# A change to a kernel

A Trainium2 kernel in raw Bass. Each change is traced through the code before it is run; then its result is given, and at the end why.

## The inputs

The reference program's inputs, by name, type and shape:

~~~text
x: float32 [1, 256, 256]
ctx_768: float32 [1, 4096, 192]
mask_1x1xSxS2_bk0: bool [1, 1, 256, 4096]
L0_xattn_ln_gamma: float32 [256]
L0_xattn_ln_beta: float32 [256]
L0_xattn_Wq: float32 [256, 1024]
L0_xattn_Wkv: float32 [192, 2048]
L0_xattn_Wo: float32 [1024, 256]
L0_xattn_bo: float32 [256]
L0_attn_Wqkv_w: float32 [768, 256]
L0_attn_Wqkv_b: float32 [768]
L0_attn_proj: float32 [24, 16]
L0_attn_out_w: float32 [256, 256]
L0_attn_out_b: float32 [256]
L0_ffn_w_q: float32 [2048, 256]
L0_ffn_keys: float32 [8, 64, 2, 128]
L0_ffn_expert_down: float32 [4096, 256]
L0_ffn_expert_up: float32 [4096, 256]
L0_ffn_norm_w: float32 [256]
L1_xattn_Wq: float32 [256, 256]
L1_xattn_bq: float32 [256]
L1_xattn_Wk: float32 [192, 256]
L1_xattn_bk: float32 [256]
L1_xattn_Wv: float32 [192, 256]
L1_xattn_bv: float32 [256]
L1_attn_wq: float32 [256, 256]
L1_attn_bq: float32 [256]
L1_attn_wk: float32 [256, 256]
L1_attn_bk: float32 [256]
L1_attn_wv: float32 [256, 256]
L1_attn_bv: float32 [256]
L1_attn_wo: float32 [256, 256]
L1_attn_bo: float32 [256]
L1_ffn_W_gate_router: float32 [256, 8]
L1_ffn_expert_bias: float32 [8]
L1_ffn_Wg: float32 [8, 256, 192]
L1_ffn_Wu: float32 [8, 256, 192]
L1_ffn_Wd: float32 [8, 192, 256]
L1_ffn_Wg_s: float32 [256, 192]
L1_ffn_Wu_s: float32 [256, 192]
L1_ffn_Wd_s: float32 [192, 256]
~~~

## The kernel

This version passes the check below. Parts that the changes do not touch are left out, as marked.

~~~python
from contextlib import ExitStack
import numpy as np
import concourse.bass as bass
from concourse import mybir
ACT = mybir.ActivationFunctionType
ALU = mybir.AluOpType
AX = mybir.AxisListType
F32 = mybir.dt.float32
F32R = mybir.dt.float32r
BF16 = mybir.dt.bfloat16
U32 = mybir.dt.uint32
I32 = mybir.dt.int32
U8 = mybir.dt.uint8
P = 128
T = 256
TT = T // P
D = 256
# ... lines 18 to 20 left out
BLK = 512
NBLK = S2 // BLK
KT_PER = BLK // P
XH, XD = 16, 64
XP = XH // 2
# ... lines 26 to 30 left out
GS = 16
# ... lines 32 to 40 left out
class Chain:
    def __init__(self, eng, sem):
        self.eng, self.sem, self.n = eng, sem, 0
    def __call__(self, ins):
        self.n += 1
        ins.then_inc(self.sem, 1)
        self.eng.wait_ge(self.sem, self.n)
def build(nc, a, out):
    with ExitStack() as ctx:
# ... lines 50 to 53 left out
        def sem(name):
            return ctx.enter_context(nc.semaphore(name))
        bank = [ctx.enter_context(nc.psum_tensor(f"bank{i}", [P, 512], F32)) for i in range(8)]
        ident = sb("ident", [P, P])
# ... lines 58 to 80 left out
        keys = region_a[:, 0:4096].rearrange("p (m n) -> p m n", m=XP)
        v_blk = region_a[:, 4096:8192].rearrange("p (k n) -> p k n", k=KT_PER)
        wkv = region_a[:, 8192:12288].rearrange("p (c n) -> p c n", c=2)
        wq = region_a[:, 12288:14336].rearrange("p (c n) -> p c n", c=2)
        o_acc = region_g[:, 0:2048].rearrange("p (m n) -> p m n", m=XP)
        prob = region_g[:, 2048:4096].rearrange("p (b e k) -> p b e k", b=2, e=2)
# ... lines 87 to 92 left out
        alpha = region_u[:, 5248:7296].rearrange("p (m t e d) -> p m t e d", m=XP, t=TT, e=2)
        region_d = sb("region_d", [P, 8192])
        probT = region_d[:, 4096:8192].rearrange("p (b e k q) -> p b e k q", b=2, e=2, k=KT_PER)
# ... lines 96 to 209 left out
        nm_run = sb("nm_run", [P, XP, TT, 2])
        nm_blk = sb("nm_blk", [P, XP, TT, 2])
        nm_new = sb("nm_new", [P, XP, TT, 2])
        m_diff = sb("m_diff", [P, XP, TT, 2])
        l_blk = sb("l_blk", [P, XP, TT, 2])
        l_run = sb("l_run", [P, XP, TT, 2])
        x_in, ident_in, columns_in, weights_in, mask_in, small_in, wkv_in, wo_in = (
            sem(n) for n in ("x_in", "ident_in", "columns_in", "weights_in", "mask_in", "small_in", "wkv_in", "wo_in"))
        rows_in, bias_added = sem("rows_in"), sem("bias_added")
        ctx_landed = sem("ctx_landed")
        dve_step = sem("dve_step")
        consts_set = sem("consts_set")
        blocks_seen, blocks_counted, range_set = sem("blocks_seen"), sem("blocks_counted"), sem("range_set")
        xn_ready, xnT_psum, xnT_ready = sem("xn_ready"), sem("xnT_psum"), sem("xnT_ready")
        q_psum, q_ready = sem("q_psum"), sem("q_ready")
        bias_ready, kv_psum, k_ready, v_ready = (
            sem(n) for n in ("bias_ready", "kv_psum", "k_ready", "v_ready"))
        s_ready, nm_blk_ready, nm_ready, diff_ready, prob_ready, alpha_ready = (
# ... lines 228 to 234 stand in the diff
        stored = sem("stored")
        late_w_in, ctxT_in, ctx_rows_in, masks5_in, moe_in, moe_small_in = (
            sem(n) for n in ("late_w_in", "ctxT_in", "ctx_rows_in", "masks5_in", "moe_in", "moe_small_in"))
        q4_psum, q4_ready, qk4_psum, qk4_ready = (
            sem(n) for n in ("q4_psum", "q4_ready", "qk4_psum", "qk4_ready"))
        s4_psum, nm4_ready, diff4_ready, p4_ready, alpha4_ready, p4T_psum, p4T_ready0, p4T_ready1, o4_psum, o4_added = (
            sem(n) for n in ("s4_psum", "nm4_ready", "diff4_ready", "p4_ready", "alpha4_ready", "p4T_psum",
                             "p4T_ready0", "p4T_ready1", "o4_psum", "o4_added"))
        v5_ready = sem("v5_ready")
        o4_normed, o4T_psum, o4T_ready, ones4_set = (
            sem(n) for n in ("o4_normed", "o4T_psum", "o4T_ready", "ones4_set"))
        qkv5_psum, qkv5_ready, s5_psum, s5_ready, p5_ready, p5T_psum, p5T_ready, o5_psum = (
            sem(n) for n in ("qkv5_psum", "qkv5_ready", "s5_psum", "s5_ready", "p5_ready", "p5T_psum", "p5T_ready",
                             "o5_psum"))
        owner6_ready = sem("owner6_ready")
        router_psum, router_exp, w6_ready, w6T_psum, w6T_ready, gate_psum, up6_psum, silu_ready, h6_ready = (
            sem(n) for n in ("router_psum", "router_exp", "w6_ready", "w6T_psum", "w6T_ready", "gate_psum", "up6_psum",
                             "silu_ready", "h6_ready"))
        up_in = sem("up_in")
        sim_in, experts_in, wsim_psum, wsim_ready, iota_in = (
            sem(n) for n in ("sim_in", "experts_in", "wsim_psum", "wsim_ready", "iota_in"))
        sim_psum, down_psum, gelu_ready, chosen_ready, chosenT_psum = (
            sem(n) for n in ("sim_psum", "down_psum", "gelu_ready", "chosen_ready", "chosenT_psum"))
        hit_ready, hot_ready, mixw_psum, hidden_ready = (
            sem(n) for n in ("hit_ready", "hot_ready", "mixw_psum", "hidden_ready"))
        lin_in, norm_done = sem("lin_in"), sem("norm_done")
        qk2_psum, q2_ready, k2_ready, v2_psum, v2_ready = (
            sem(n) for n in ("qk2_psum", "q2_ready", "k2_ready", "v2_psum", "v2_ready"))
        fq_psum, fk_psum, k_maxed, k_stab_ready, fq_arg, fk_arg, fq_ready, fk_ready = (
            sem(n) for n in ("fq_psum", "fk_psum", "k_maxed", "k_stab_ready", "fq_arg", "fk_arg", "fq_ready", "fk_ready"))
        pvhT_ready, turned_psum = sem("pvhT_ready"), sem("turned_psum")
        s2_psum, s2_ready, p2_ready, p2T_psum, p2T_even, p2T_odd, pv2_psum = (
            sem(n) for n in ("s2_psum", "s2_ready", "p2_ready", "p2T_psum", "p2T_even", "p2T_odd", "pv2_psum"))
        fT_psum, fqT_ready, fkT_ready, mix_psum, mix_ready, hv_psum = (
            sem(n) for n in ("fT_psum", "fqT_ready", "fkT_ready", "mix_psum", "mix_ready", "hv_psum"))
        gap_ready, gap_exp, att_ready, attT_psum, attT_ready = (
            sem(n) for n in ("gap_ready", "gap_exp", "att_ready", "attT_psum", "attT_ready"))
        norms = [0]
        def refine_rstd(dve, step):
            step(nc.vector.reciprocal(rstd[:, :], root[:, :]))
            step(nc.vector.tensor_tensor(newton[:, :], var[:, :], rstd[:, :], ALU.mult))
            step(nc.vector.tensor_tensor(newton[:, :], newton[:, :], rstd[:, :], ALU.mult))
            step(nc.vector.tensor_scalar(newton[:, :], newton[:, :], -0.5, 1.5, ALU.mult, ALU.add))
            step(nc.vector.tensor_tensor(rstd[:, :], rstd[:, :], newton[:, :], ALU.mult))
        def take_root(act, nth):
            act.wait_ge(var_ready, nth)
            nc.scalar.activation(root[:, :], var[:, :], ACT.Sqrt).then_inc(root_ready, 1)
        def layer_norm(dve, step, src, dst, after):
# ... lines 283 to 288 left out
            nc.vector.tensor_scalar(var[:, :], mv[:, :, 1], *SCALE_AND_EPS[norms[0]], ALU.mult, ALU.add).then_inc(var_ready, 1)
# ... lines 290 to 292 left out
            for t in range(TT):
                ins = nc.vector.tensor_scalar(dst[:, t], src[:, t], mv[:, t, 0:1], rstd[:, t:t + 1],
                                              ALU.subtract, ALU.mult)
# ... lines 296 to 298 left out
        def turn_xn(pe, nth, into):
            pe.wait_ge(xn_ready, TT * nth)
            for c in range(DC):
                for t in range(TT):
                    mm = nc.tensor.transpose(into[c][:, t * P:(t + 1) * P],
                                             xn[:, t, c * P:(c + 1) * P], ident[:, :])
            mm.then_inc(xnT_psum, 1)
        def turn_and_project(pe, nth, src, banks, w, dst):
            pe.wait_ge(att_ready, nth)
            for c in range(DC):
                for t in range(TT):
                    mm = nc.tensor.transpose(banks[c][:, t * P:(t + 1) * P], src[:, t, c * P:(c + 1) * P], ident[:, :])
                mm.then_inc(attT_psum, 1)
            pe.wait_ge(attT_ready, 2 * nth)
            for t in range(TT):
                into = dst[:, t * D:(t + 1) * D]
                for c in range(DC):
# ... lines 316 to 321 stand in the diff
            sp.dma_start(x_res[:, :, :], a["x"].rearrange("(t p) d -> p t d", p=P)).then_inc(x_in, 16)
            sp.dma_start(ident[:, :], a["ident"]).then_inc(ident_in, 16)
            sp.dma_start(mask_w.bitcast(U32).rearrange("p (t w) -> p t w", t=TT),
                         a["mask"].rearrange("(t p) w -> p t w", p=P)).then_inc(mask_in, 16)
# ... lines 326 to 329 left out
            for k in range(2):
                own, cols = slice(64 * k, 64 * k + 64), slice(1024 * k, 1024 * k + 1024)
                sp.dma_start(wkv[own, 1, cols], a["Wkv"][P:CD, cols]).then_inc(wkv_in, 16)
            sp.wait_ge(range_set, 1)
            first = sp.value_load(rng_i[0:1, 0:1], min_val=0, max_val=NBLK - 1)
            n_blocks = sp.value_load(rng_i[0:1, 1:2], min_val=1, max_val=NBLK)
            def load_block(b):
                sp.dma_start(ctx_a[:, :], a["ctxT"][0:P, bass.ds(b * BLK, BLK)]).then_inc(ctx_landed, 16)
                for k in range(2):
                    sp.dma_start(ctx_b[64 * k:64 * k + 64, :], a["ctxT"][P:CD, bass.ds(b * BLK, BLK)]
                                 ).then_inc(ctx_landed, 16)
            load_block(within(first, NBLK - 1))
            sp.dma_start(rows[:, :], a["rows"].partition_broadcast(P)).then_inc(rows_in, 16)
            with sp.Fori(0, n_blocks) as i:
                sp.wait_ge(kv_psum, i * XP + XP)
# ... lines 345 to 387 left out
        def _(pe):
# ... lines 389 to 393 left out
            for m in range(8):
# ... lines 395 to 399 left out
                    mm.then_inc(q_psum, 1)
                if m == 1:
                    pe.wait_ge(blocks_seen, 1)
                    for t in range(TT):
# ... lines 404 to 413 stand in the diff
                nc.tensor.matmul(bank[2 * s][:, :], lhsT=wkv[:, 0, own], rhs=ctx_a[:, :], start=True, stop=False)
                nc.tensor.matmul(bank[2 * s + 1][:, :], lhsT=ctx_a[:, tile], rhs=wkv[:, 0, cols],
                                 start=True, stop=False)
                nc.tensor.matmul(bank[2 * s][:, :], lhsT=wkv[0:64, 1, own], rhs=ctx_b[0:64, :],
                                 start=False, stop=True)
                mm = nc.tensor.matmul(bank[2 * s + 1][:, :], lhsT=ctx_b[64:128, tile], rhs=wkv[64:128, 1, cols],
# ... lines 420 to 432 stand in the diff
                base32 = pe.snap(i * 32)
                base48 = pe.snap(i * 48)
                def scores(p, t):
# ... lines 436 to 499 stand in the diff
                        mm = nc.tensor.matmul(bank[p // 2][64 * e:64 * e + 64, p % 2 * T + t * P:p % 2 * T + (t + 1) * P],
                                              lhsT=l_blk[:, p, t, e:e + 1].to_broadcast([P, XD]), rhs=ident[:, :],
                                              start=True, stop=True)
                if p % 2:
# ... lines 504 to 539 left out
            def scores2(c):
                if c >= 1:
                    pe.wait_ge(mix_ready, 4 * c)
                for t in range(TT):
                    for g in range(4):
                        mm = nc.tensor.matmul(bank[4 + g][:, t * T:(t + 1) * T],
                                              lhsT=of_head(q2T, g, c, slice(t * P, (t + 1) * P)),
                                              rhs=of_head(k2T, g, c, slice(0, T)), start=True, stop=True)
# ... lines 548 to 563 left out
            def turn2(c, g):
# ... lines 565 to 568 left out
                for j in range(TT):
                    for t in range(TT):
                        mm = nc.tensor.transpose(bank[g % 2][:, (2 * j + t) * P:(2 * j + t + 1) * P],
                                                 p2[:, c % 2, g, t, j * P:(j + 1) * P], ident[:, :])
# ... lines 573 to 575 left out
            def values2(c):
# ... lines 577 to 580 left out
                for j in range(TT):
                    for g in range(4):
                        mm = nc.tensor.matmul(head_rows(c, g, slice(0, T)), lhsT=v2[:, j, 4 * c + g, :],
                                              rhs=p2T[c % 2][:, g, j * T:(j + 1) * T], start=j == 0, stop=j == TT - 1)
                mm.then_inc(pv2_psum, 1)
            def products(c):
                pe.wait_ge(s2_ready, 4 * c + 4)
                for j, cols in ((0, slice(0, T)), (1, slice(P, T))):
                    for g in range(4):
                        mm = nc.tensor.matmul(bank[4 + g][:, j * T:j * T + T - j * P],
                                              lhsT=of_head(fkT, g, c, slice(j * P, (j + 1) * P)),
# ... lines 592 to 594 left out
            def mixed_values(c):
                pe.wait_ge(mix_ready, 4 * (c + 1))
                for g in range(4):
                    nc.tensor.matmul(head_rows(c, g, slice(T, 2 * T)), lhsT=v2[:, 0, 4 * c + g, :],
                                     rhs=mixed[:, c % 2, g, 0:T], start=True, stop=False)
                for g in range(4):
                    mm = nc.tensor.matmul(head_rows(c, g, slice(T + P, 2 * T)), lhsT=v2[:, 1, 4 * c + g, :],
                                          rhs=mixed[:, c % 2, g, T:T + P], start=False, stop=True)
                mm.then_inc(hv_psum, 1)
            def turn_features(f, first):
                for c in range(4):
                    for t in range(TT):
                        mm = nc.tensor.transpose(bank[first + c // 2][:, (c % 2) * T + t * P:(c % 2) * T + (t + 1) * P],
                                                 f[:, t, 4 * c:4 * c + 4, :].rearrange("p h m -> p (h m)"), ident[:, :])
# ... lines 609 to 667 left out
            with pe.Fori(0, P // GS // 2) as i:
                two = pe.snap(i * 2)
                for g in range(2):
                    pe.wait_ge(hot_ready, two + (g + 1))
                    pe.wait_ge(hidden_ready, two + (g + 1))
                    for s in range(GS):
                        for w in range(3):
                            for t in range(TT):
                                own = slice(64 * t, 64 * t + 64)
# ... lines 677 to 707 left out
            def scores4(u):
# ... lines 709 to 711 left out
                for half in range(2):
                    dst = bank[2 * (u % 2) + half][:, :]
                    keys = slice(i * 1024 + half * 512, i * 1024 + half * 512 + 512)
# ... lines 715 to 745 left out
            for t in range(TT):
                mm = nc.tensor.transpose(bank[0][:, t * P:(t + 1) * P], o4[:, t, 0:P], ident[:, :])
            mm.then_inc(o4T_psum, 1)
            for t in range(TT):
                mm = nc.tensor.transpose(bank[1][0:CD - P, t * P:(t + 1) * P], o4[:, t, P:CD], ident[:, :])
# ... lines 751 to 778 left out
            for t in range(TT):
                pe.wait_ge(p5_ready, t + 1)
                for j in range(TT):
                    mm = nc.tensor.transpose(bank[0][:, (2 * t + j) * P:(2 * t + j + 1) * P], p5[:, t, j * P:(j + 1) * P],
                                             ident[:, :])
# ... lines 784 to 804 left out
            def gate_and_up(m):
# ... lines 806 to 815 left out
                if m == 0:
                    pe.wait_ge(w6_ready, 1)
                    for t in range(TT):
                        mm = nc.tensor.transpose(bank[2][0:MOE + 1, t * P:(t + 1) * P], r6[:, 5, t, :], ident[:, :])
# ... lines 820 to 840 left out
        def _(act):
# ... lines 842 to 844 left out
            for c in range(DC):
                nc.scalar.activation(xnT[:, c, :], bank[c][:, 0:T], ACT.Identity, bias=column("L0_xattn_ln_beta", c),
                                     scale=column("L0_xattn_ln_gamma", c)).then_inc(xnT_ready, 1)
            for j in range(4):
# ... lines 849 to 870 stand in the diff
                                             accum_out=l_blk[:, p, t, e:e + 1]).then_inc(prob_ready, 1)
# ... lines 872 to 895 stand in the diff
                nc.scalar.copy(w_sim[:, k // 2, (k % 2) * 512:(k % 2 + 1) * 512], bank[(3, 2, 6, 7)[k]][:, :]
                               ).then_inc(wsim_ready, 1)
            act.wait_ge(xnT_psum, 2)
            nc.scalar.copy(xnT[:, 0, :], bank[0][:, 0:T]).then_inc(xnT_ready, 1)
# ... lines 900 to 909 left out
            def copy_features(nth, first, fT, ready):
                for k in range(2):
                    act.wait_ge(fT_psum, nth + k)
# ... lines 913 to 915 left out
            def exps2(c, g):
                h = 4 * c + g
                act.wait_ge(s2_ready, h + 1)
                for t in range(TT):
                    own = p2[:, c % 2, g, t, :]
                    ins = nc.scalar.activation(own, own, ACT.Exp, scale=-1.0, bias=nm2[:, t, h:h + 1],
                                               accum_out=sum2[:, t, h:h + 1])
                ins.then_inc(p2_ready, 1)
            def copy_p2T(c, g):
# ... lines 925 to 927 left out
                nc.scalar.copy(p2T[c % 2][:, g, :], bank[0][:, :]).then_inc(p2T_even, 1)
            def copy_values(c):
                act.wait_ge(hv_psum, c + 1)
                nc.scalar.copy(pvhT[:, c], bank[2 + c % 2][:, :].rearrange("p (w n) -> p w n", w=2)
                               ).then_inc(pvhT_ready, 1)
# ... lines 933 to 938 left out
            for c in range(1, 4):
# ... lines 940 to 942 left out
                if c >= 2:
                    copy_values(c - 2)
# ... lines 945 to 948 left out
            copy_values(2)
            act.wait_ge(gap_ready, 1)
            nc.scalar.activation(stat[:, 1], stat[:, 0], ACT.Exp, scale=-1.0).then_inc(gap_exp, 1)
            copy_values(3)
            act.wait_ge(attT_psum, 1)
            nc.scalar.copy(attT[:, 0, :], bank[0][:, 0:T]).then_inc(attT_ready, 1)
# ... lines 955 to 965 left out
            nc.scalar.copy(xnT[:, 0, :], bank[0][:, 0:T]).then_inc(xnT_ready, 1)
            act.wait_ge(qk4_psum, 1)
            nc.scalar.copy(qk_a, bank[3][:, 0:T]).then_inc(qk4_ready, 1)
# ... lines 969 to 979 left out
            def copy_p4T(u):
# ... lines 981 to 983 left out
                nc.scalar.copy(p4T[:, u % 2, 0:512], bank[4][:, :]).then_inc(p4T_ready0, 1)
# ... lines 985 to 990 left out
            nc.scalar.copy(o4T_a, bank[0][:, 0:T]).then_inc(o4T_ready, 1)
            take_root(act, 5)
            act.wait_ge(xnT_psum, 5)
            nc.scalar.copy(xnT[:, 0, :], bank[0][:, 0:T]).then_inc(xnT_ready, 1)
# ... lines 995 to 1003 left out
            nc.scalar.copy(attT[:, 0, :], bank[2][:, 0:T]).then_inc(attT_ready, 1)
            take_root(act, 6)
            act.wait_ge(xnT_psum, 6)
            nc.scalar.copy(xnT[:, 0, :], bank[0][:, 0:T]).then_inc(xnT_ready, 1)
# ... lines 1008 to 1015 left out
                nc.scalar.activation(silu6[0:n, m % 2, :], bank[3 + m % 2][0:n, 0:T], ACT.Silu).then_inc(silu_ready, 1)
        @block.vector
        def _(dve):
            step = Chain(dve, dve_step)
# ... lines 1020 to 1025 stand in the diff
                nc.vector.tensor_tensor(x_res[:, :, :], x_res[:, :, :], row(name), ALU.add).then_inc(bias_added, 1)
            def find_blocks():
                dve.wait_ge(mask_in, 16)
                step(nc.vector.tensor_reduce(seen[:, :, :],
                                             mask_w.bitcast(U32).rearrange("p (t b w) -> p t b w", t=TT, b=NBLK),
                                             AX.X, ALU.max))
                nc.vector.tensor_scalar(seen[:, :, :], seen[:, :, :], 1.0, None, ALU.min).then_inc(blocks_seen, 1)
            def find_range():
# ... lines 1034 to 1038 left out
                step(nc.vector.tensor_tensor(ends.rearrange("p (k b) -> p k b", k=2),
                                             counted.unsqueeze(1).to_broadcast([1, 2, NBLK]),
                                             blk_ends[:, :].rearrange("p (k b) -> p k b", k=2), ALU.mult))
                step(nc.vector.tensor_reduce(both, ends.rearrange("p (k b) -> p k b", k=2), AX.X, ALU.min))
                step(nc.vector.tensor_scalar(begin, both[:, 0:1], float(NBLK), float(NBLK - 1), ALU.add, ALU.min))
                step(nc.vector.tensor_tensor(minus_n, begin, both[:, 1:2], ALU.add))
                step(nc.vector.tensor_scalar(rng[:, 3 * NBLK + 4:3 * NBLK + 5], minus_n, -1.0, 1.0, ALU.mult, ALU.max))
                nc.vector.tensor_copy(rng_i[:, 0:1], begin)
                nc.vector.tensor_copy(rng_i[:, 1:2], rng[:, 3 * NBLK + 4:3 * NBLK + 5]).then_inc(range_set, 1)
            layer_norm(dve, step, x_res, xn, after=xn_ready)
            find_blocks()
            find_range()
# ... lines 1051 to 1067 stand in the diff
                base32 = dve.snap(i * 32)
                at = within(first + i, NBLK - 1) * BLK
                nc.vector.tensor_scalar(bias_h[:, :, :], mask_b[:, :, bass.ds(at, BLK)], -1.0, -MASKED,
# ... lines 1071 to 1077 stand in the diff
                        ins = nc.vector.tensor_tensor_reduce(bank[2 * s + e][:, :], bank[2 * s + e][:, :],
                                                             bias_h[:, t, :], -1.0, 3e38, ALU.add, ALU.min,
                                                             accum_out=nm_blk[:, p, t, e:e + 1])
                    ins.then_inc(nm_blk_ready, 1)
                    dve.wait_ge(nm_blk_ready, base16 + (u + 1))
                    nc.vector.tensor_tensor(nm_new[:, p, t, :], nm_blk[:, p, t, :], nm_run[:, p, t, :],
                                            ALU.min).then_inc(nm_ready, 1)
# ... lines 1085 to 1129 stand in the diff
                                        bank[j][:, :].rearrange("p (m q) -> p m q", m=2), ALU.mult
                                        ).then_inc(oT_ready, 1)
            dve.wait_ge(rows_in, 16)
            add_bias("L0_xattn_bo")
            dve.wait_ge(y_psum, 1)
            dve.wait_ge(bias_added, 1)
            for t in range(TT):
                ins = nc.vector.tensor_tensor(x_res[:, t], x_res[:, t], bank[4 + t][:, 0:D], ALU.add)
# ... lines 1138 to 1144 left out
            step(nc.vector.tensor_scalar(qk_bias[:, 0:8], qk_bias[:, 0:8], 0.5, None, ALU.mult))
            dve.wait_ge(xnT_psum, 2)
            nc.vector.tensor_copy(xnT[:, 1, :], bank[1][:, 0:T]).then_inc(xnT_ready, 1)
            for m in range(4):
                dve.wait_ge(qk2_psum, 1 + m // 2)
                nc.vector.tensor_scalar(q2T[:, m, :], bank[2 + m // 2][:, (m % 2) * T:(m % 2 + 1) * T], 0.5,
                                        qk_bias[:, m:m + 1], ALU.mult, ALU.add).then_inc(q2_ready, 1)
            dve.wait_ge(q2_ready, 4)
            nc.vector.tensor_tensor(q2sq, q2T, q2T, ALU.mult).then_inc(q2_ready, 1)
            dve.wait_ge(v2_psum, 1)
            nc.vector.tensor_tensor(v2[:, :, :, 0:16], bank[0][:, :].rearrange("p (t h d) -> p t h d", t=TT, h=LH),
                                    row("L0_attn_v_b").rearrange("p t (h d) -> p t h d", h=LH), ALU.add
# ... lines 1157 to 1160 left out
            def maxima2(c, g):
# ... lines 1162 to 1165 left out
                for t in range(TT):
                    ins = nc.vector.tensor_tensor_reduce(p2[:, c % 2, g, t, :], bank[4 + g][:, t * T:(t + 1) * T],
                                                         band[:, t, :], -1.0, 3e38, ALU.add, ALU.min,
# ... lines 1169 to 1175 left out
            def mix(c):
                if c >= 2:
                    dve.wait_ge(hv_psum, c - 1)
                for g in range(4):
                    dve.wait_ge(mix_psum, 4 * c + g + 1)
                    nc.vector.tensor_tensor(mixed[:, c % 2, g, :], bank[4 + g][:, 0:T + P], mixT, ALU.mult
# ... lines 1182 to 1210 left out
            step(nc.vector.tensor_tensor(stat[:, 0], nm2[:, :, :], q_ls[:, :, :], ALU.add))
            for t in range(TT):
                ins = nc.vector.tensor_tensor(stat[:, 0, t], stat[:, 0, t], k_stab[:, :], ALU.add)
# ... lines 1214 to 1216 left out
            nc.vector.tensor_tensor(stat[:, 1], stat[:, 1], sum2[:, :, :], ALU.mult)
# ... lines 1218 to 1223 left out
            for t in range(TT):
                nc.vector.tensor_tensor(att[:, t], by_head(4 + t)[:, :, 0:16], per_head(3, t), ALU.mult)
# ... lines 1226 to 1228 left out
            step(nc.vector.tensor_tensor(stat[:, 2], stat[:, 2], stat[:, 1], ALU.add))
            step(nc.vector.reciprocal(stat[:, 2], stat[:, 2]))
            for t in range(TT):
                ins = nc.vector.tensor_tensor(lin[:, t], by_head(6 + t)[:, :, 0:16], per_head(2, t), ALU.mult)
            step(ins)
            for t in range(TT):
                ins = nc.vector.tensor_tensor(att[:, t], att[:, t], lin[:, t], ALU.add)
# ... lines 1236 to 1240 left out
            nc.vector.tensor_tensor(x_res[:, :, :], x_res[:, :, :],
                                    bank[2][:, :].rearrange("p (t d) -> p t d", t=TT), ALU.add).then_inc(x_ready, 1)
# ... lines 1243 to 1280 left out
            for k in range(2):
                for t in range(TT):
                    step(nc.vector.tensor_tensor(pick, rank[:, k, t, :].unsqueeze(2).to_broadcast([P, 64, 8]),
                                                 iota[:, 0:8].unsqueeze(1).to_broadcast([P, 64, 8]), ALU.is_equal))
                    keys = top_f[:, t].rearrange("p (h s) k -> p h s k", s=2)[:, :, k, :]
# ... lines 1286 to 1314 left out
            def weigh(g, n, at):
                dve.wait_ge(mixw_psum, n + n)
                for t in range(TT):
                    own = hidden[:, :, bass.ds(at + t * P, GS)]
# ... lines 1319 to 1333 left out
            nc.vector.tensor_tensor(x_res[:, :, :], x_res[:, :, :],
                                    bank[6][:, :].rearrange("p (t d) -> p t d", t=TT), ALU.add).then_inc(x_ready, 1)
# ... lines 1336 to 1344 left out
            for m in range(DC):
                nc.vector.tensor_scalar(q4T[:, m, :], bank[2][:, m * T:(m + 1) * T], column("L1_xattn_bq", m), None,
                                        ALU.add).then_inc(q4_ready, 1)
# ... lines 1348 to 1368 left out
            def add_values4(u):
# ... lines 1370 to 1372 left out
                nc.vector.scalar_tensor_tensor(o4[:, t, :], o4[:, t, :], alpha4[:, u:u + 1], bank[6 + u % 2][:, 0:CD],
                                               ALU.mult, ALU.add).then_inc(o4_added, 1)
            def add_sums4(u):
                t = u % TT
                dve.wait_ge(alpha4_ready, u + 1)
                step(nc.vector.scalar_tensor_tensor(l4[:, t:t + 1], l4[:, t:t + 1], alpha4[:, u:u + 1],
                                                    sum4[:, u, 0:1], ALU.mult, ALU.add))
                step(nc.vector.tensor_tensor(l4[:, t:t + 1], l4[:, t:t + 1], sum4[:, u, 1:2], ALU.add))
# ... lines 1381 to 1391 left out
            for t in range(TT):
                nc.vector.tensor_scalar(o4[:, t, :], o4[:, t, :], l4[:, t:t + 1], None, ALU.mult).then_inc(o4_normed, 1)
# ... lines 1394 to 1396 left out
            nc.vector.tensor_tensor(x_res[:, :, :], x_res[:, :, :],
                                    bank[2][:, :].rearrange("p (t d) -> p t d", t=TT), ALU.add).then_inc(x_ready, 1)
# ... lines 1399 to 1403 left out
            for m in range(DC):
                nc.vector.tensor_scalar(q5T[:, m, :], bank[3][:, m * T:(m + 1) * T], column("L1_attn_bq", m),
                                        D ** -0.5, ALU.add, ALU.mult).then_inc(qkv5_ready, 1)
            dve.wait_ge(qkv5_psum, 3)
            nc.vector.tensor_tensor(v5, bank[5][:, :].rearrange("p (t n) -> p t n", t=TT), row("L1_attn_bv"), ALU.add
                                    ).then_inc(v5_ready, 1)
            dve.wait_ge(masks5_in, 32)
            for t in range(TT):
                dve.wait_ge(s5_psum, t + 1)
                step(nc.vector.tensor_tensor(s5[:, t], bank[6 + t][:, 0:T], keep5[:, t], ALU.mult))
                nc.vector.tensor_tensor_reduce(s5[:, t], s5[:, t], fill5[:, t], -1.0, 3e38, ALU.add, ALU.min,
# ... lines 1415 to 1420 left out
            for t in range(TT):
                ins = nc.vector.tensor_scalar(att_flat[:, t], bank[1][:, t * D:(t + 1) * D], l4[:, t:t + 1], None, ALU.mult)
# ... lines 1423 to 1427 left out
            nc.vector.tensor_tensor(x_res[:, :, :], x_res[:, :, :],
                                    bank[4][:, :].rearrange("p (t d) -> p t d", t=TT), ALU.add).then_inc(x_ready, 1)
# ... lines 1430 to 1432 left out
            step(nc.vector.tensor_scalar(w6T[0:OWNERS, :], ones[0:OWNERS, 0:1].to_broadcast([OWNERS, T]), 0.0, None,
                                         ALU.mult))
# ... lines 1435 to 1439 left out
            step(nc.vector.tensor_scalar(score, score, 1.0, None, ALU.add))
            step(nc.vector.reciprocal(score, score))
            step(nc.vector.tensor_tensor(biased, score, ebias6.unsqueeze(1).to_broadcast([P, TT, MOE]), ALU.add))
# ... lines 1443 to 1452 left out
            for t in range(TT):
                ins = nc.vector.scalar_tensor_tensor(chosen1[:, t], iota6, best2[:, t, 1:2], chosen1[:, t],
                                                     ALU.is_equal, ALU.add)
            step(ins)
            step(nc.vector.tensor_tensor(chosen1, chosen1, score, ALU.mult))
            step(nc.vector.tensor_reduce(r6_s[:, :], chosen1, AX.X, ALU.add))
            step(nc.vector.tensor_scalar(r6_s[:, :], r6_s[:, :], 1e-20, None, ALU.add))
            step(nc.vector.reciprocal(r6_s[:, :], r6_s[:, :]))
            for t in range(TT):
                ins = nc.vector.tensor_scalar(weight[:, t], chosen1[:, t], r6_s[:, t:t + 1], None, ALU.mult)
# ... lines 1463 to 1468 left out
            for m in range(FT):
# ... lines 1470 to 1472 left out
                step(nc.vector.tensor_tensor(h6[0:n, m, :], bank[5 + m % 2][0:n, 0:T], silu6[0:n, m % 2, :], ALU.mult))
                nc.vector.tensor_tensor(h6[0:n, m, :], bank[5 + m % 2][0:n, T:2 * T], h6[0:n, m, :], ALU.mult
                                        ).then_inc(h6_ready, 1)
            dve.wait_ge(y_psum, 6)
            for t in range(TT):
                ins = nc.vector.tensor_tensor(x_res[:, t], x_res[:, t], bank[(7, 0)[t]][:, 0:D], ALU.add)
# ... lines 1479 to 1484 stand in the diff
            pool.wait_ge(down_psum, ET // 2)
            nc.gpsimd.memset(ctxT_b[CD - P:CD - P + 1], 1.0).then_inc(ones4_set, 1)
            pool.wait_ge(moe_small_in, 64)
            nc.gpsimd.tensor_copy(owner6_r[0:OWNERS, :], owner6).then_inc(owner6_ready, 1)
def by_tile(m):
    return m.astype(np.float32).reshape(TT, P, T).transpose(1, 0, 2).reshape(P, -1)
def laid_out(i):
# ... lines 1492 to 1504 left out
    a = {
# ... lines 1506 to 1531 left out
        "ident": np.eye(P, dtype=np.float32),
# ... lines 1533 to 1547 left out
~~~

## The check

Each version is built for the chip and then run in the instruction-level simulator with its race detector on. The run must end, and the outputs must be finite and agree with the reference within bounds. A version can fail by a data race, a semaphore race, a deadlock, NaN or inf, wrong values, a read of memory that it has not written, or a refusal by the build. The simulator fills memory that was never written with NaN and refuses most reads of bytes that still belong to an earlier tile.

## Change 1, to the kernel above

~~~diff
--- before.py
+++ after.py
@@ -228,7 +228,7 @@
             sem(n) for n in ("s_ready", "nm_blk_ready", "nm_ready", "diff_ready", "prob_ready", "alpha_ready"))
         pT_psum, pT_even, pT_odd, o_psum, o_scaled, o_added = (
             sem(n) for n in ("pT_psum", "pT_even", "pT_odd", "o_psum", "o_scaled", "o_added"))
-        l_scaled, run_kept = sem("l_scaled"), sem("run_kept")
+        l_scaled, l_added, run_kept = sem("l_scaled"), sem("l_added"), sem("run_kept")
         l_ready, recip_psum = sem("l_ready"), sem("recip_psum")
         oT_ready, y_psum, x_ready = sem("oT_ready"), sem("y_psum"), sem("x_ready")
         var_ready, root_ready = sem("var_ready"), sem("root_ready")
@@ -316,6 +316,11 @@
                     mm = nc.tensor.matmul(into, lhsT=attT[:, c, t * P:(t + 1) * P], rhs=w[:, c, :],
                                           start=c == 0, stop=c == DC - 1)
             mm.then_inc(y_psum, 1)
+        USERS = [("kv", 0), ("kv", 1)]
+        for p in range(XP):
+            USERS += [(p, 0), (p, 1)] + ([("kv", p + 2)] if p + 2 < XP else [])
+        def slot_of(*user):
+            return USERS.index(user) % 2
         block = ctx.enter_context(nc.Block())
         @block.sync
         def _(sp):
@@ -404,10 +409,8 @@
                         mm = nc.tensor.matmul(bank[2][0:1, 0:NBLK], lhsT=ones[:, 0:1], rhs=seen[:, t, :],
                                               start=t == 0, stop=t == TT - 1)
                     mm.then_inc(blocks_counted, 1)
-            def slot_of(p, t):
-                return t if p == XP - 1 else (p + t) % 2
             def keys_and_values(p):
-                own, s = slice(p * P, (p + 1) * P), p % 2
+                own, s = slice(p * P, (p + 1) * P), slot_of("kv", p)
                 half, k = p // KT_PER, p % KT_PER
                 cols = slice(1024 + half * 512, 1024 + half * 512 + 512)
                 tile = slice(k * P, (k + 1) * P)
@@ -420,13 +423,36 @@
                                       start=False, stop=True)
                 mm.then_inc(kv_psum, 1)
             pe.wait_ge(wkv_in, 48)
-            pe.wait_ge(ctx_landed, 48)
             pe.wait_ge(blocks_counted, 1)
-            keys_and_values(0)
             pe.wait_ge(range_set, 1)
-            keys_and_values(1)
             n_blocks = pe.value_load(rng_i[0:1, 1:2], min_val=1, max_val=NBLK)
             pe.wait_ge(q_ready, 4)
+            def turn(p, t, base16, base32):
+                u = 2 * p + t
+                for e in range(2):
+                    pe.wait_ge(prob_ready, base32 + (2 * u + e + 3))
+                    pe.wait_ge((pT_even, pT_odd)[e], base16 + (u + 2))
+                    for k in range(KT_PER):
+                        mm = nc.tensor.transpose(bank[4 + e][:, k * P:(k + 1) * P],
+                                                 prob[:, u % 2, e, k * P:(k + 1) * P], ident[:, :])
+                    mm.then_inc(pT_psum, 1)
+            def values(p, base8, base16):
+                m, into = p % XP, bank[6 + (p + 1) % 2]
+                pe.wait_ge(o_added, base8 + (p + 2))
+                pe.wait_ge(alpha_ready, base16 + (2 * p + 4))
+                for t in range(TT):
+                    nc.tensor.transpose(into[:, T + t * P:T + (t + 1) * P],
+                                        alpha[:, m, t].rearrange("p e d -> p (e d)"), ident[:, :])
+                if p >= 0:
+                    pe.wait_ge(v_ready, base8 + (KT_PER if p < KT_PER else XP))
+                pe.wait_ge(pT_even, base16 + (2 * p + 4))
+                pe.wait_ge(pT_odd, base16 + (2 * p + 4))
+                for k in range(KT_PER):
+                    for e in range(2):
+                        mm = nc.tensor.matmul(into[64 * e:64 * e + 64, 0:T],
+                                              lhsT=v_blk[:, k, (2 * m + e) * XD:(2 * m + e + 1) * XD],
+                                              rhs=probT[:, m % 2, e, k, :], start=k == 0, stop=k == KT_PER - 1)
+                mm.then_inc(o_psum, 1)
             with pe.Fori(0, n_blocks) as i:
                 base8 = pe.snap(i * 8)
                 base16 = pe.snap(i * 16)
@@ -436,64 +462,38 @@
                     s = slot_of(p, t)
                     pe.wait_ge(k_ready, base8 + (p + 1))
                     if p == XP - 1:
-                        pe.wait_ge(prob_ready, base32 + (4 * (p - 1) + 2 * t + 2))
-                    elif t == 1 or p == 0:
+                        pe.wait_ge(prob_ready, base32 + (2 * (2 * p + t - 2) + 4))
+                    elif p == 0 or t == 1:
                         pe.wait_ge(k_ready, base8 + (p + t + 1))
                         pe.wait_ge(v_ready, base8 + (p + t + 1))
                     else:
-                        pe.wait_ge(prob_ready, base32 + 4 * p)
+                        pe.wait_ge(prob_ready, base32 + (4 * p + 2))
                     for e in range(2):
                         own = slice(64 * e, 64 * e + 64)
                         mm = nc.tensor.matmul(bank[2 * s + e][:, :], lhsT=qT[own, p, t * P:(t + 1) * P],
                                               rhs=keys[own, p, :], start=True, stop=True)
                     mm.then_inc(s_ready, 1)
-                def turn(p, t):
-                    u = 2 * p + t
-                    for e in range(2):
-                        pe.wait_ge(prob_ready, base32 + (2 * u + e + 1))
-                        if u >= 1:
-                            pe.wait_ge((pT_even, pT_odd)[e], base16 + u)
-                        for k in range(KT_PER):
-                            mm = nc.tensor.transpose(bank[4 + e][:, k * P:(k + 1) * P],
-                                                     prob[:, u % 2, e, k * P:(k + 1) * P], ident[:, :])
-                        mm.then_inc(pT_psum, 1)
-                def values(p):
-                    pe.wait_ge(o_added, base8 + (p + 1))
-                    pe.wait_ge(alpha_ready, base16 + (2 * p + 2))
-                    for t in range(TT):
-                        nc.tensor.transpose(bank[6 + p % 2][:, T + t * P:T + (t + 1) * P],
-                                            alpha[:, p, t].rearrange("p e d -> p (e d)"), ident[:, :])
-                    pe.wait_ge(v_ready, base8 + (KT_PER if p < KT_PER else XP))
-                    pe.wait_ge(pT_even, base16 + (2 * p + 2))
-                    pe.wait_ge(pT_odd, base16 + (2 * p + 2))
-                    for k in range(KT_PER):
-                        for e in range(2):
-                            mm = nc.tensor.matmul(bank[6 + p % 2][64 * e:64 * e + 64, 0:T],
-                                                  lhsT=v_blk[:, k, (2 * p + e) * XD:(2 * p + e + 1) * XD],
-                                                  rhs=probT[:, p % 2, e, k, :], start=k == 0, stop=k == KT_PER - 1)
-                    mm.then_inc(o_psum, 1)
+                pe.wait_ge(ctx_landed, base48 + 48)
+                keys_and_values(0)
+                turn(-1, 1, base16, base32)
+                keys_and_values(1)
                 for p in range(XP):
                     scores(p, 0)
+                    if p == 0:
+                        values(-1, base8, base16)
+                    else:
+                        turn(p - 1, 1, base16, base32)
+                    scores(p, 1)
                     if p >= 1:
-                        turn(p - 1, 1)
-                    if p >= 2:
-                        values(p - 2)
-                    scores(p, 1)
-                    turn(p, 0)
+                        values(p - 1, base8, base16)
+                    turn(p, 0, base16, base32)
                     if p + 2 < XP:
-                        pe.wait_ge(prob_ready, base32 + (4 * p + 2))
                         keys_and_values(p + 2)
-                pe.wait_ge(ctx_landed, base48 + 96)
-                pe.wait_ge(prob_ready, base32 + 30)
-                keys_and_values(0)
-                values(XP - 2)
-                turn(XP - 1, 1)
-                pe.wait_ge(prob_ready, base32 + 32)
-                keys_and_values(1)
-                values(XP - 1)
+            turn(-1, 1, n_blocks * 16, n_blocks * 32)
+            values(-1, n_blocks * 8, n_blocks * 16)
             pe.wait_ge(l_ready, 1)
-            pe.wait_ge(k_ready, n_blocks * XP + 2)
-            pe.wait_ge(v_ready, n_blocks * XP + 2)
+            pe.wait_ge(k_ready, n_blocks * XP)
+            pe.wait_ge(v_ready, n_blocks * XP)
             for p in range(XP):
                 for t in range(TT):
                     for e in range(2):
@@ -849,22 +849,26 @@
                 act.wait_ge(q_psum, j + 1)
                 nc.scalar.activation(qT[:, 2 * j:2 * j + 2, :], bank[4 + j][:, :].rearrange("p (m q) -> p m q", m=2),
                                      ACT.Copy, scale=XD ** -0.5).then_inc(q_ready, 1)
-            def copy_keys(p, n):
-                act.wait_ge(kv_psum, n)
-                nc.scalar.copy(keys[:, p, :], bank[2 * (p % 2)][:, :]).then_inc(k_ready, 1)
-            copy_keys(0, 1)
-            copy_keys(1, 2)
             act.wait_ge(range_set, 1)
             n_blocks = act.value_load(rng_i[0:1, 1:2], min_val=1, max_val=NBLK)
+            def turned_half(p, t, e, base32):
+                u = 2 * p + t
+                act.wait_ge(pT_psum, base32 + (2 * u + e + 3))
+                nc.scalar.copy(probT[:, p % XP % 2, e, :, t * P:(t + 1) * P],
+                               bank[4 + e][:, :].rearrange("p (k q) -> p k q", k=KT_PER)
+                               ).then_inc((pT_even, pT_odd)[e], 1)
             with act.Fori(0, n_blocks) as i:
                 base8 = act.snap(i * 8)
                 base16 = act.snap(i * 16)
                 base32 = act.snap(i * 32)
+                def copy_keys(p):
+                    act.wait_ge(kv_psum, base8 + (p + 1))
+                    nc.scalar.copy(keys[:, p, :], bank[2 * slot_of("kv", p)][:, :]).then_inc(k_ready, 1)
                 def exps(p, t):
-                    u, s = 2 * p + t, t if p == XP - 1 else (p + t) % 2
+                    u, s = 2 * p + t, slot_of(p, t)
                     act.wait_ge(nm_ready, base16 + (u + 1))
                     if u >= 2:
-                        act.wait_ge(pT_psum, base32 + 2 * (u - 1))
+                        act.wait_ge(pT_psum, base32 + 2 * u)
                     for e in range(2):
                         nc.scalar.activation(prob[:, u % 2, e, :], bank[2 * s + e][:, :], ACT.Exp,
                                              scale=-1.0, bias=nm_new[:, p, t, e:e + 1],
@@ -872,24 +876,21 @@
                     act.wait_ge(diff_ready, base16 + (u + 1))
                     nc.scalar.activation(alpha[:, p, t], m_diff[:, p, t, :].unsqueeze(2).to_broadcast([P, 2, XD]), ACT.Exp
                                          ).then_inc(alpha_ready, 1)
-                def copy_pT(p, t):
-                    u = 2 * p + t
-                    act.wait_ge(pT_psum, base32 + (2 * u + 1))
-                    if t == 0:
-                        act.wait_ge(o_added, base8 + (p + 1))
-                    nc.scalar.copy(probT[:, p % 2, 0, :, t * P:(t + 1) * P],
-                                   bank[4][:, :].rearrange("p (k q) -> p k q", k=KT_PER)).then_inc(pT_even, 1)
+                copy_keys(0)
+                for e in range(2):
+                    turned_half(-1, 1, e, base32)
+                copy_keys(1)
                 for p in range(XP):
+                    if p >= 1:
+                        for e in range(2):
+                            turned_half(p - 1, 1, e, base32)
                     exps(p, 0)
-                    if p >= 1:
-                        copy_pT(p - 1, 1)
                     exps(p, 1)
-                    copy_pT(p, 0)
+                    turned_half(p, 0, 0, base32)
                     if p + 2 < XP:
-                        copy_keys(p + 2, base8 + (p + 3))
-                copy_keys(0, base8 + 9)
-                copy_pT(XP - 1, 1)
-                copy_keys(1, base8 + 10)
+                        copy_keys(p + 2)
+            for e in range(2):
+                turned_half(-1, 1, e, n_blocks * 32)
             take_root(act, 2)
             for k in range(4):
                 act.wait_ge(wsim_psum, k + 1)
@@ -1020,6 +1021,7 @@
             nc.vector.memset(ones[:, :], 1.0).then_inc(consts_set, 1)
             nc.vector.memset(nm_run[:, :, :, :], -2 * MASKED).then_inc(consts_set, 1)
             nc.vector.memset(l_run[:, :, :, :], 0.0)
+            nc.vector.memset(l_blk[:, XP - 1], 0.0)
             step(nc.vector.memset(o_acc, 0.0))
             dve.wait_ge(x_in, 16)
             def add_bias(name):
@@ -1051,17 +1053,22 @@
             step(nc.vector.tensor_reduce(any_q[:, :], seen[:, :, :], AX.X, ALU.max))
             step(nc.vector.reciprocal(is_row[:, :], any_q[:, :]))
             step(nc.vector.tensor_tensor(is_row[:, :], is_row[:, :], any_q[:, :], ALU.mult))
-            def copy_values(p, n):
-                dve.wait_ge(kv_psum, n)
-                nc.vector.tensor_copy(v_blk[:, p % KT_PER, p // KT_PER * 512:p // KT_PER * 512 + 512],
-                                      bank[2 * (p % 2) + 1][:, :]).then_inc(v_ready, 1)
             dve.wait_ge(range_set, 1)
             first = dve.value_load(rng_i[0:1, 0:1], min_val=0, max_val=NBLK - 1)
             n_blocks = dve.value_load(rng_i[0:1, 1:2], min_val=1, max_val=NBLK)
             mask_b = mask_w.bitcast(U8).rearrange("p (t k) -> p t k", t=TT)
             nc.vector.tensor_copy(any_q[:, :], any_q[:, :]).then_inc(o_added, 2)
-            copy_values(0, 1)
-            copy_values(1, 2)
+            def add_values(p, base8, base16):
+                m, nth, turned = p % XP, base8 + (p + 2), bank[6 + (p + 1) % 2]
+                dve.wait_ge(alpha_ready, base16 + (2 * p + 4))
+                nc.vector.tensor_tensor(l_run[:, m], l_run[:, m], alpha[:, m, :, :, 0], ALU.mult).then_inc(l_scaled, 1)
+                dve.wait_ge(l_scaled, nth)
+                nc.vector.tensor_tensor(l_run[:, m], l_run[:, m], l_blk[:, m], ALU.add).then_inc(l_added, 1)
+                dve.wait_ge(o_psum, nth)
+                nc.vector.tensor_tensor(o_acc[:, m, :], o_acc[:, m, :], turned[:, T:2 * T], ALU.mult
+                                        ).then_inc(o_scaled, 1)
+                dve.wait_ge(o_scaled, nth)
+                nc.vector.tensor_tensor(o_acc[:, m, :], o_acc[:, m, :], turned[:, 0:T], ALU.add).then_inc(o_added, 1)
             with dve.Fori(0, n_blocks) as i:
                 base8 = dve.snap(i * 8)
                 base16 = dve.snap(i * 16)
@@ -1071,7 +1078,7 @@
                                         ALU.add, ALU.mult).then_inc(bias_ready, 1)
                 dve.wait_ge(bias_ready, i + 1)
                 def maxima(p, t):
-                    u, s = 2 * p + t, t if p == XP - 1 else (p + t) % 2
+                    u, s = 2 * p + t, slot_of(p, t)
                     dve.wait_ge(s_ready, base16 + (u + 1))
                     nc.vector.memset(turns[:, u:u + 1], 0.0)
                     for e in range(2):
@@ -1085,45 +1092,35 @@
                     dve.wait_ge(nm_ready, base16 + (u + 1))
                     nc.vector.tensor_tensor(m_diff[:, p, t, :], nm_new[:, p, t, :], nm_run[:, p, t, :],
                                             ALU.subtract).then_inc(diff_ready, 1)
-                def copy_pT(p, t):
-                    u = 2 * p + t
-                    dve.wait_ge(pT_psum, base32 + (2 * u + 2))
-                    nc.vector.tensor_copy(probT[:, p % 2, 1, :, t * P:(t + 1) * P],
+                def turned_half(p):
+                    dve.wait_ge(pT_psum, base32 + (4 * p + 4))
+                    nc.vector.tensor_copy(probT[:, p % 2, 1, :, 0:P],
                                           bank[5][:, :].rearrange("p (k q) -> p k q", k=KT_PER)).then_inc(pT_odd, 1)
-                def add_values(p):
-                    dve.wait_ge(o_psum, base8 + (p + 1))
-                    nc.vector.tensor_tensor(o_acc[:, p, :], o_acc[:, p, :], bank[6 + p % 2][:, T:2 * T], ALU.mult
-                                            ).then_inc(o_scaled, 1)
-                    dve.wait_ge(o_scaled, base8 + (p + 1))
-                    nc.vector.tensor_tensor(o_acc[:, p, :], o_acc[:, p, :], bank[6 + p % 2][:, 0:T], ALU.add
-                                            ).then_inc(o_added, 1)
+                def copy_values(p):
+                    dve.wait_ge(kv_psum, base8 + (p + 1))
+                    nc.vector.tensor_copy(v_blk[:, p % KT_PER, p // KT_PER * 512:p // KT_PER * 512 + 512],
+                                          bank[2 * slot_of("kv", p) + 1][:, :]).then_inc(v_ready, 1)
+                copy_values(0)
+                copy_values(1)
                 for p in range(XP):
                     maxima(p, 0)
+                    if p == 0:
+                        add_values(-1, base8, base16)
+                    maxima(p, 1)
                     if p >= 1:
-                        copy_pT(p - 1, 1)
-                    if p >= 2:
-                        add_values(p - 2)
-                    maxima(p, 1)
-                    copy_pT(p, 0)
+                        add_values(p - 1, base8, base16)
+                    turned_half(p)
                     if p + 2 < XP:
-                        copy_values(p + 2, base8 + (p + 3))
-                copy_values(0, base8 + 9)
-                add_values(XP - 2)
-                copy_pT(XP - 1, 1)
-                dve.wait_ge(alpha_ready, base16 + 16)
-                nc.vector.tensor_tensor(l_run[:, :, :, :], l_run[:, :, :, :], alpha[:, :, :, :, 0], ALU.mult
-                                        ).then_inc(l_scaled, 1)
-                dve.wait_ge(l_scaled, i + 1)
-                nc.vector.tensor_tensor(l_run[:, :, :, :], l_run[:, :, :, :], l_blk[:, :, :, :], ALU.add)
+                        copy_values(p + 2)
                 nc.vector.tensor_copy(nm_run[:, :, :, :], nm_new[:, :, :, :]).then_inc(run_kept, 1)
                 dve.wait_ge(run_kept, i + 1)
-                copy_values(1, base8 + 10)
-                add_values(XP - 1)
+            add_values(-1, n_blocks * 8, n_blocks * 16)
+            dve.wait_ge(l_added, n_blocks * XP + 1)
             step(nc.vector.reciprocal(l_run[:, :, :, :], l_run[:, :, :, :]))
             for t in range(TT):
                 ins = nc.vector.tensor_scalar(l_blk[:, :, t, :], l_run[:, :, t, :], is_row[:, t:t + 1], None, ALU.mult)
             ins.then_inc(l_ready, 1)
-            dve.wait_ge(o_added, n_blocks * XP + 2)
+            dve.wait_ge(o_added, n_blocks * XP + 3)
             for j in range(4):
                 dve.wait_ge(recip_psum, j + 1)
                 nc.vector.tensor_tensor(oT[:, 2 * j:2 * j + 2, :], o_acc[:, 2 * j:2 * j + 2, :],
@@ -1479,6 +1476,10 @@
             ins.then_inc(x_ready, 1)
         @block.gpsimd
         def _(pool):
+            nc.gpsimd.memset(prob[:, 1], 0.0).then_inc(prob_ready, 2)
+            nc.gpsimd.memset(alpha[:, XP - 1], 0.0).then_inc(alpha_ready, 2)
+            nc.gpsimd.memset(probT[:, 1], 0.0).then_inc(pT_even, 1)
+            nc.gpsimd.memset(v_blk[:, :, 1024 - 2 * XD:1024], 0.0).then_inc(pT_odd, 1)
             pool.wait_ge(k_maxed, 1)
             nc.gpsimd.partition_all_reduce(k_stab[:, :], k_max[:, :], P, bass.bass_isa.ReduceOp.max
                                            ).then_inc(k_stab_ready, 1)
~~~

### Trace

1. Hunks in order.
   - Semaphores: `l_added` is added.
   - `USERS` and `slot_of(*user)` replace the parity rule for banks 0-3.
   - PE prelude: `keys_and_values(0)` and `(1)` and the wait on `ctx_landed` 48 leave.
   - PE functions: `turn` and `values` move out of the loop, take bases, and gain a virtual p = -1. They touch banks 4-7, `prob`, `probT`, `alpha`, `v_blk`.
   - PE loop: `scores` waits change, the order changes, the two wrap-around key blocks leave, and one `turn` and one `values` follow the loop.
   - ACT: `copy_keys`, `exps` and `turned_half` are re-based, and the wait on `o_added` before `probT` leaves.
   - DVE: `l_blk[:, XP - 1]` is zeroed. `add_values` now also updates `l_run` per pair. `copy_values` moves into the loop.
   - Pool: four memsets give head starts to `prob_ready` (2), `alpha_ready` (2), `pT_even` (1), `pT_odd` (1).

2. Slots. The list is kv0, kv1, (0,0), (0,1), kv2, (1,0), (1,1), kv3, and so on to (7,1), 24 entries. Slots are kv0=0, kv1=1, (0,0)=0, (0,1)=1, kv2=0, (1,0)=1, (1,1)=0, kv3=1. Because 24 is even, the next block's kv0 takes slot 0 again. Each user must wait for the reader of the user two places earlier.
   - (0,0) follows kv0: `k_ready` and `v_ready` at base8+1.
   - (1,0) follows (0,1), u=1: needs `prob_ready` 2u+4 = 6, and the code gives 4p+2 = 6.
   - (6,0) follows (5,1), u=11: 26, given 26.
   - (7,0) follows (6,0), u=12: 28, given 2*(14-2)+4 = 28.

   These four agree.

3. The removed wait `pe.wait_ge(prob_ready, base32 + (4 * p + 2))` guarded kv(p+2) against (p,0). Is anything left to do so? `turn(p, 0, base16, base32)` now precedes it and waits for `prob_ready` at 2u+e+3, which for u=2p, e=1 is 4p+4, the count after both exponentials of (p,0). At the block edge, kv0 follows (7,0), covered by `turn(7,0)`, and kv1 follows (7,1), covered by `turn(-1,1)` placed just before it.

4. Head starts of the counts. `turn(-1,1)` waits `prob_ready` 1 and 2 and `pT_even`, `pT_odd` at u+2 = 1, all from Pool. ACT then waits `pT_psum` 1 and 2, so its first `prob_ready` increment follows Pool's.

   For `alpha_ready`, could ACT alone meet the wait for 2? `exps(0,1)` needs `nm_ready` 2, and DVE reaches `maxima(0,1)` only after `add_values(-1)`, which itself waits `alpha_ready` 2. ACT therefore supplies at most 1, and Pool's 2 is needed.

5. `probT` without the old `o_added` wait on ACT. `turned_half(p, 0, 0, base32)` writes `probT[:, p % 2]`, last read by `values(p-2)`. That call stands before `turn(p,0)` on PE, and the Trainium skill's TensorE page says matmuls start and complete in program order, so the `pT_psum` increment that ACT waits for follows the read.

6. Banks 6 and 7. `values(p)` uses bank 6+(p+1)%2: -1→6, 0→7, 6→7, and the next -1→6. It waits `o_added` at p+2. The head start is 2 and `add_values(-1)` makes 3, so `values(1)`, which reuses bank 6, waits for 3. The final `n_blocks * XP + 3` equals 2 + 8n + 1, and `l_added` reaches 8n+1 as awaited.

7. `v_blk` and its counter. `values` keeps `pe.wait_ge(v_ready, base8 + (KT_PER if p < KT_PER else XP))`, where KT_PER = 512/128 = 4. The data need this: a pair with m < 4 reads all four `k` tiles of the first 512 columns, which come from kv0 to kv3. The old prelude copies left, and `copy_values` is the only printed incrementer of `v_ready`. The final wait `n_blocks * XP` fits eight per block. The new Pool memset of `v_blk` increments `pT_odd`, not `v_ready`.

   When does PE issue kv3 relative to `values(0)`?

8. PE, first block, base8 = 0, by hand.
   - Before the pair loop: kv0, `turn(-1,1)`, kv1.
   - p=0: `scores(0,0)`, `values(-1)` (skips the `v_ready` wait because p < 0), `scores(0,1)`, `turn(0,0)`, kv2.
   - p=1: `scores(1,0)`, `turn(0,1)`, `scores(1,1)`, `values(0)`, `turn(1,0)`, kv3.

   `values(0)` waits `v_ready` >= 4. By then PE has issued kv0, kv1 and kv2 only, so `kv_psum` can reach 3. DVE's `copy_values(3)` waits `dve.wait_ge(kv_psum, base8 + (p + 1))` = 4. `v_ready` therefore stops at 3.

9. Could something else release PE? PE waits in program order on its own queue, so kv3 cannot pass the wait. The old code called `values(p - 2)` at trip p: `values(0)` came in trip 2, after kv3 in trip 1. The new call `values(p - 1, base8, base16)` is a trip earlier, but its wait still asks for the full half.

   Does PE reach `values(0)` at all? `scores(1,1)` waits `k_ready` and `v_ready` at 3, which kv2 gives. `turn(0,1)` needs `prob_ready` 5 and 6, from `exps(0,1)`, and the `pT_even`/`pT_odd` value 3, from the copies of `turn(0,0)`. DVE runs `maxima(0,0)`, `add_values(-1)`, `maxima(0,1)`, `turned_half(0)`, `copy_values(2)`, all fed. Inside `values(0)` itself, `o_added` 2 and `alpha_ready` 4 are met, and PE stops at `v_ready`. DVE then needs `o_psum` 2 from `values(0)` in `add_values(0)`, so it stalls too. The ring is closed.

   The second half has the same fault: `values(4)` in trip 5 waits for 8 while kv7 is issued at the end of that trip.

10. Remaining places. The prefetch of a further block after the last trip is no longer awaited by PE. SP's later lines are left out, so its fate is not decided here. The new memsets run on Pool over SBUF views, which is legal memory for it. The dtypes of the regions are left out. Whether early users overlap `region_u` or `region_d` is likewise unseen.

11. Weighing. The bank, `probT` and counter checks above close. The wait in `values(0)` for a fourth `v_ready`, ahead of the kv3 that alone produces it, is certain on every schedule in the first block. The forecast is a deadlock, met before any output is produced.

Verdict before the run: it deadlocks (chance of passing: 3 in 100).

### Result

The version deadlocked.

~~~text
DeadlockException: Deadlock detected!
simulate(): machine quiescent with 11 timeline(s) still parked — deadlock:
  Core 0: DVE waits for PE, PE waits for DVE.
  The program has branches, so an instruction said to be still to come may never run.
  Core 0: DVE is stuck at I-2835 (TensorTensor, kernel.py:1068): o_psum (Sem134) is 1 and must be >= 2. PE I-275 (Matmult, kernel.py:452) adds 1 on each pass of its loop, and PE is stuck in that loop at I-342; 8 more instructions would add to it.
  Core 0: PE is stuck at I-342 (EventSemaphore, just before kernel.py:452): v_ready (Sem124) is 3 and must be >= 4. DVE I-2765 (TensorCopy, kernel.py:1101) adds 1 on each pass of its loop, and DVE is stuck in that loop at I-2835; 7 more instructions would add to it.
  Core 0: PL is stuck at I-4024 (PartitionAllReduce, kernel.py:1484): k_maxed (Sem215) is 0 and must be >= 1. DVE I-3163 (TensorTensor, kernel.py:1192) would add 1, but comes 215 instructions after I-2835, where DVE is stuck.
  Core 0: SP 
~~~

## Trying a fix

Steps 8 and 9 found it: PE parks at I-342 with `v_ready` 3 of 4, and DVE at I-2835 with `o_psum` 1 of 2. A repair must put kv3 and its copy before `values(0)` and `add_values(0)`; the same move serves `values(4)`.

~~~diff
--- before.py
+++ after.py
@@ -485,9 +485,9 @@
                         turn(p - 1, 1, base16, base32)
                     scores(p, 1)
-                    if p >= 1:
-                        values(p - 1, base8, base16)
                     turn(p, 0, base16, base32)
                     if p + 2 < XP:
                         keys_and_values(p + 2)
+                    if p >= 1:
+                        values(p - 1, base8, base16)
             turn(-1, 1, n_blocks * 16, n_blocks * 32)
             values(-1, n_blocks * 8, n_blocks * 16)
@@ -1108,9 +1108,9 @@
                         add_values(-1, base8, base16)
                     maxima(p, 1)
-                    if p >= 1:
-                        add_values(p - 1, base8, base16)
                     turned_half(p)
                     if p + 2 < XP:
                         copy_values(p + 2)
+                    if p >= 1:
+                        add_values(p - 1, base8, base16)
                 nc.vector.tensor_copy(nm_run[:, :, :, :], nm_new[:, :, :, :]).then_inc(run_kept, 1)
                 dve.wait_ge(run_kept, i + 1)
~~~

In trip 1 kv3 and `copy_values(3)` now come first, so `v_ready` reaches 4; trip 5 likewise reaches 8. `values(p - 1)` reads the other `probT` half from the one `turn(p, 0)` feeds, and that turn already waits for the same `pT_odd` count. All counts per block stay. The main risk is elsewhere: the last context load that PE no longer awaits, and the Pool memsets over regions whose early users are left out. Chance of passing: 66 in 100.

The patched version passed the check.

The run confirms that kv3 and its copy, placed before `values(0)` and `add_values(0)`, end the ring; it was not run on a chip. The patch cures the fault and keeps values one pair behind. It gives up `values(p - 1)` ahead of `turn(p, 0)` in all trips from 1, though only trips 1 and 5 need it. The pass showed no fault from the context load or the Pool memsets, a risk resting on left-out lines.

## Why change 1 failed

The rule, from the code, is that a queue cannot pass its own wait to issue what satisfies it. In the first kernel the `v_ready` wait was the same, but `values(p - 2)` put `values(0)` in trip 2, after `keys_and_values(3)` in trip 1. A chip would hang too: the Trainium skill's debugging page names unsatisfiable semaphore waits as a cause of hangs.

The trace in hindsight. The forecast of a deadlock was right. Steps 8 and 9 decided it, and both hold.

Step 9's second case, `values(4)` in trip 5, was not reached in the failing run, since the first ring stops earlier. The patched version keeps that call in trip 5 but places it after `keys_and_values(7)`.

Step 10 left its doubts open on left-out lines. The deadlock did not settle them; the patched version passed with the Pool memsets and the unawaited last load as they were.

To carry over. When a consumer in a software-pipelined loop is moved a trip earlier, recount each of its waits against what the same queue has issued by that point. A wait for a whole group, here `KT_PER` value blocks, can ask for an item issued later in the same trip.
